# A change to a kernel

A Trainium2 kernel in raw Bass. Each change is traced through the code before it is run; then its result is given, and at the end why.

## The inputs

From the reference program:

~~~python
kernel_name = 'mk_seq_postln_d1_jaxref_r8_d2a42f'
~~~

The reference program's inputs, by name, type and shape:

~~~text
L0_attn_x: float32 [16, 256, 128]
L0_attn_Wq: float32 [128, 128]
L0_attn_Wk: float32 [32, 128]
L0_attn_Wv: float32 [32, 128]
L0_attn_Wg: float32 [32, 128]
L0_attn_Wo: float32 [128, 128]
L0_attn_q_gain: float32 [16]
L0_attn_lambda_param: float32 [16]
L0_ffn_cn_w1: float32 [128, 128]
L0_ffn_cn_b1: float32 [128]
L0_ffn_cn_w2: float32 [128, 64]
L0_ffn_cn_b2: float32 [64]
L0_ffn_cn_w3: float32 [64, 32]
L0_ffn_cn_b3: float32 [32]
L0_ffn_cn_w4: float32 [32, 1]
L0_ffn_cn_b4: float32 [1]
L0_ffn_gc_w1: float32 [128, 64]
L0_ffn_gc_b1: float32 [64]
L0_ffn_gc_w2: float32 [64, 32]
L0_ffn_gc_b2: float32 [32]
L0_ffn_gc_w3: float32 [32, 1]
L0_ffn_gc_b3: float32 [1]
L0_ffn_adaptive_range: float32 [1]
~~~

## The kernel

This version passes the check below. Parts that the changes do not touch are left out, as marked.

~~~python
import concourse.bass as bass
from concourse import mybir
from contextlib import ExitStack
F32 = mybir.dt.float32
BF16 = mybir.dt.bfloat16
I32 = mybir.dt.int32
ALU = mybir.AluOpType
ACT = mybir.ActivationFunctionType
AX = mybir.AxisListType
BATCH, SEQ, DIM = 16, 256, 128
HEADS, G, HD = 16, 4, 8
R = HEADS // G
HALF = HD // 2
T = SEQ // 128
KV = G * HD
QK = DIM + KV
PROJ = DIM + 3 * KV
SLOTS = 8
OUTROW = HALF + 1
PAD = 3 * OUTROW
VWIDTH = PAD + 32
SAFE_GAIN = 8.0
FUTURE = -1e30
CYCLES = 3
TOK = BATCH * SEQ
NEWTON = 2
ROOT_BITS = float(0x5F3759DF)
LN_EPS = 1e-5
TINY = 1e-15
RMS_EPS = 1.1920928955078125e-07
KINDS = [(0, 0), (0, 1), (1, 1)]
DIAGONAL = (0, 2)
PAIRS = G // 2
EDGE = 64
PAST, LATE, EARLY = range(3)
TILES = ([(PAST, s, h) for s in range(2) for h in range(PAIRS)] + [(LATE, s, h) for s in range(2) for h in range(PAIRS)]
         + [(EARLY, None, h) for h in range(PAIRS)])
EARLY_PAD = OUTROW
EARLY_WIDTH = EARLY_PAD + 32
BLOCKS = len(KINDS) * R * 2
def reach(eng, sem, n):
    if not isinstance(n, int) or n > 0:
        eng.wait_ge(sem, n)
def reach_alone(eng, sem, n, zeros_ready):
    eng.wait_ge(zeros_ready, 1)
    reach(eng, sem, n)
def block_kernel(nc, A, out):
    ctx = ExitStack()
    with ctx:
        def sb(name, shape, dt=F32):
            return ctx.enter_context(nc.sbuf_tensor(name, shape, dt))
        def ps(name, shape, dt=F32):
            return ctx.enter_context(nc.psum_tensor(name, shape, dt))
        def sem(name):
            return ctx.enter_context(nc.semaphore(name))
# ... lines 56 to 93 left out
        NQ = T * R * 2 * G
        NK = T * 2 * G
# ... lines 96 to 120 left out
        X0 = sb("X0", [128, TOK])
        xsum = sb("xsum", [128, BATCH])
        X = sb("X", [128, TOK])
        Y = sb("Y", [128, TOK])
        cn_w1 = sb("cn_w1", [128, 128])
# ... lines 126 to 129 left out
        cn_b2 = sb("cn_b2", [128, 1])
# ... lines 131 to 151 left out
        h1 = sb("h1", [128, 4 * 512])
        h2 = sb("h2", [128, 2 * 512])
        h3 = sb("h3", [128, 512])
        coup = sb("coup", [128, 4, 512])
# ... lines 156 to 161 left out
        result = sb("result", [128, 4, 4, DIM])
        S = [ps(f"S{i}", [128, 2, R * 128]) for i in range(2)]
        O = ps("O", [128, R * 128])
        MA = ps("MA", [128, 512])
        MB = ps("MB", [128, 512])
        MC = ps("MC", [128, 512])
        Z_BANKS = (S[0][:, 0, :], S[0][:, 1, :], O[:, :], MC[:, :])
        BACK_BANKS = (S[1][:, 0, :], S[1][:, 1, :], MA[:, :], MB[:, :])
        MB16 = MB[:, :].bitcast(BF16)
        MC16 = MC[:, :].bitcast(BF16)
        names = ("w_proj_loaded trig_gain_loaded ident_future_loaded w_out_loaded ffn_loaded tables_ready zeros_ready biases_halved "
                 "proj_done qkvg_ready gate_ready values_ready early_values_ready "
                 "square_done sum_sq_done sum_eps_done bits_step_done estimate_ready root_step_done rstd_ready turned_done rotated_done roped_done "
                 "part0_done rest1_done part1_done parts_ready gain_step_done bounded_ready "
# ... lines 176 to 178 left out
                 "o_ready o_turned rden_done heads_done heads_turned headsT_ready projected summed_done "
                 "stats_done moments_done var_eps_done ln_rstd_ready x1_ready x1_turned X0_ready xsum_ready "
                 "zeros_done powers_ready w_out_step_done gains_ready g1_done hg1_ready g2_done hg2_ready g3_done tanh_g_ready steady_done ratio_ready first_Y_loaded "
                 "h3_done gelu3_done "
                 "turned_back f_stats_done f_moments_done f_var_done f_rstd_done f_shift_done result_ready").split()
        n_ = {n: sem(n) for n in names}
# ... lines 185 to 187 left out
        exp_done = [sem(f"exp_done_{n}") for n in range(len(TILES))]
        pv_done = [sem(f"pv_done_{m}") for m in range(len(TILES) // 2)]
        h1_done = [sem(f"h1_done{c}") for c in range(2)]
        gelu1_done = [sem(f"gelu1_done{c}") for c in range(2)]
        h2_done = [sem(f"h2_done{c}") for c in range(2)]
        gelu2_done = [sem(f"gelu2_done{c}") for c in range(2)]
        z_done = [sem(f"z_done{j}") for j in range(4)]
        tanh_done = [sem(f"tanh_done{j}") for j in range(4)]
# ... lines 196 to 200 left out
        def batches(eng, step):
            step(0, 0, 0)
            step(1, 1, 0)
            with eng.Fori(1, BATCH // 2 - 1) as i:
                step(eng.snap(i * 2), 0, i)
                step(eng.snap(i * 2 + 1), 1, i)
            step(BATCH - 2, 0, BATCH // 2 - 1)
            step(BATCH - 1, 1, BATCH // 2 - 1)
        def cycles(half_cycle):
            for u in range(2, 2 * CYCLES):
                half_cycle(u, u % 2)
        @block.sync
        def _(sp):
# ... lines 214 to 224 left out
            def load_projected(n, p):
                src = A["xT"][bass.ds(n + 2, 1)].rearrange("o d s -> d (o s)")
                sp.wait_ge(n_["proj_done"], n + 1)
                sp.dma_start(xT_in[p][:, :], src).then_inc(xT_loaded[p], 16)
            def load_residual(n, p):
                res = A["x"][bass.ds(n + 2, 1)].rearrange("o (t p) d -> p (o t) d", p=128)
                sp.wait_ge(n_["summed_done"], n + 1)
                sp.dma_start(x_res[p][:, :, :], res).then_inc(res_loaded[p], 16)
            def swap_halves(src, at, done):
                sp.dma_start(Y[0:64, at], src[64:128, at]).then_inc(done, 16)
                sp.dma_start(Y[64:128, at], src[0:64, at]).then_inc(done, 16)
            def swap_first(start, count):
                at = bass.ds(start, 512)
                to_low, to_high, of_low, of_high = Y[0:64, at], Y[64:128, at], X0[0:64, at], X0[64:128, at]
                sp.wait_ge(n_["X0_ready"], count * 2)
                reach(sp, n_["first_Y_loaded"], (count - 1) * 32)
                sp.dma_start(to_low, of_high).then_inc(n_["first_Y_loaded"], 16)
                sp.dma_start(to_high, of_low).then_inc(n_["first_Y_loaded"], 16)
# ... lines 243 to 280 left out
        def _(pe):
            def project(b, p, half_b):
                reach(pe, n_["qkvg_ready"], b)
                reach(pe, n_["summed_done"], b - 3)
                pe.wait_ge(xT_loaded[p], (half_b + 1) * 16)
                for t in range(T):
                    mm = pe.matmul(MA[:, t * PROJ:(t + 1) * PROJ], xT_in[p][:, t * 128:(t + 1) * 128], w_proj[:, :],
                                   start=True, stop=True)
                mm.then_inc(n_["proj_done"], 1)
            def turn_queries(b, t, parts_in="parts_ready", turned="turned"):
                pe.wait_ge(n_[parts_in], b + 1)
                if t == 1:
                    reach(pe, n_["heads_done"], b - 1)
                bank = (MC16, MB16)[t]
                for n in range(R * 2):
                    u = (t * R * 2 + n) * G
                    mm = pe.transpose(bank[:, n * 128:(n + 1) * 128],
                                      parts[:, u:u + G, :, :].rearrange("p u s d -> p (u s d)"), ident16[:, :])
                mm.then_inc(n_[f"q{t}_{turned}"], 1)
            def turn_keys(b):
                pe.wait_ge(n_["parts_ready"], b + 1)
                pe.wait_ge(n_["q0_ready"], b + 1)
                for n in range(T * 2):
                    u = NQ + n * G
                    mm = pe.transpose(MC16[:, n * 128:(n + 1) * 128],
                                      parts[:, u:u + G, :, :].rearrange("p u s d -> p (u s d)"), ident16[:, :])
                mm.then_inc(n_["k_turned"], 1)
            def group_rows(g):
                return slice(32 * g, 32 * g + 32)
            def blocks_for_maximum(b, p):
# ... lines 311 to 313 left out
                for k, (kt, qt) in enumerate(KINDS):
                    for n in range(R * 2):
# ... lines 316 to 319 left out
                        for g in range(G):
# ... lines 321 to 326 left out
                            if k in DIAGONAL:
                                mm = pe.matmul(cols, ident16[:, :], future16[:, qt, :], start=False, stop=True)
                            mm.then_inc(n_["block_part_done" if g < G - 1 else "block_scored"], 1)
                for t in range(T):
                    turn_queries(b, t, "max_parts_ready", "turned_max")
            def halves(t):
                return slice(EDGE * t, EDGE * t + EDGE)
            def one_edge(rows, n):
                return ident16[rows, rows].rearrange("p (o n) -> p o n", o=1).broadcast_to([EDGE, n, EDGE])
            def past_scores(p, bank, s, h):
                for j in range(2):
                    rows = group_rows(2 * h + j)
                    q = qT[p][rows, 1, :, s, :].rearrange("p r (e n) -> p r e n", e=2)[:, :, ::-1, :]
                    mm = pe.matmul(bank[:, j, :], kT[p][rows, 0, s, :], q, start=True, stop=True)
                return mm
            def late_scores(p, bank, s, h):
                def part(t, keys, masked):
                    for j in range(2):
                        rows = group_rows(2 * h + j)
                        mm = pe.matmul(bank[halves(keys), j, t * 256:(t + 1) * 256], kT[p][rows, t, s, halves(keys)],
                                       qT[p][rows, t, :, s, halves(1 - t)], start=True, stop=not masked)
                    return mm
# ... lines 349 to 371 left out
            def scores(b, p, n, general):
                kind, s, h = TILES[n]
                if n == 0:
                    pe.wait_ge(n_["k_ready"], b + 1)
                    pe.wait_ge(n_["q0_ready_max" if general else "q0_ready"], b + 1)
                    pe.wait_ge(n_["q1_ready_max" if general else "q1_ready"], b + 1)
                if n >= 2:
                    pe.wait_ge(exp_done[n - 2], b + 1)
                else:
                    reach(pe, exp_done[len(TILES) - 2 + n], b)
# ... lines 382 to 389 left out
            def weigh(b, p, m):
                if m == 0:
                    pe.wait_ge(n_["values_ready"], b + 1)
                    reach(pe, n_["o_ready"], b)
                if m == 4:
                    pe.wait_ge(n_["early_values_ready"], b + 1)
                for n in (2 * m, 2 * m + 1):
                    pe.wait_ge(exp_done[n], b + 1)
                s = m % 2
                if m < 2:
                    at = PAD - OUTROW * (2 + s)
                    for g in range(G):
                        mm = pe.matmul(O[32 * g:32 * g + 32, :], values[p][:, 0, g, s, at:at + 32], probs_past[:, s, g, :],
                                       start=m == 0, stop=False)
                elif m < 4:
                    for t in range(T):
                        at = PAD - OUTROW * (2 * t + s)
                        for g in range(G):
                            mm = pe.matmul(O[32 * g:32 * g + 32, :].rearrange("p (r n) -> p r n", r=R)[:, :, EDGE:],
                                           values[p][:, t, g, s, at:at + 32], probs_late[:, s, g, t * 256:(t + 1) * 256],
                                           start=False, stop=False)
                else:
                    for s in range(2):
                        at = EARLY_PAD - OUTROW * s
                        for g in range(G):
                            mm = pe.matmul(O[32 * g:32 * g + 32, :].rearrange("p (r n) -> p r n", r=R)[:, :, 0:EDGE],
                                           early_values[p][:, g, s, at:at + 32], probs_early[:, g, s * 256:(s + 1) * 256],
                                           start=False, stop=s == 1)
                mm.then_inc(pv_done[m], 1)
            def turn_outputs(b):
                pe.wait_ge(n_["o_ready"], b + 1)
                reach(pe, n_["X0_ready"], b)
                for r in range(R):
                    mm = pe.transpose(MB[:, r * 128:(r + 1) * 128], o_sb[:, r * 128:(r + 1) * 128], ident[:, :])
                mm.then_inc(n_["o_turned"], 1)
            def turn_heads(b, projected_more):
                pe.wait_ge(n_["heads_done"], b + 1)
                reach(pe, n_["summed_done"], b)
                if projected_more:
                    pe.wait_ge(n_["qkvg_ready"], b + 4)
                for t in range(T):
                    mm = pe.transpose(MA[:, t * 128:(t + 1) * 128], heads[:, t, :], ident[:, :])
                mm.then_inc(n_["heads_turned"], 1)
            def output_projection(b):
                pe.wait_ge(n_["headsT_ready"], b + 1)
                for t in range(T):
                    mm = pe.matmul(MA[:, t * 128:(t + 1) * 128], headsT[:, t * 128:(t + 1) * 128], w_out[:, :],
                                   start=True, stop=True)
                mm.then_inc(n_["projected"], 1)
            def turn_x1(b, bank=MB):
                pe.wait_ge(n_["x1_ready"], b + 1)
                if bank is not MB:
                    pe.wait_ge(gelu1_done[1], 1)
                for t in range(T):
                    mm = pe.transpose(bank[:, t * 128:(t + 1) * 128], x1[:, t, :], ident[:, :])
                mm.then_inc(n_["x1_turned"], 1)
            def attend(b, p, half_b, general):
                first, second, last = (isinstance(b, int) and b == n for n in (0, 1, BATCH - 1))
                project_more = not last and not (isinstance(b, int) and b == BATCH - 2)
                scores(b, p, 0, general)
                scores(b, p, 1, general)
                if not first:
                    weigh(b - 1, 1 - p, 4)
                scores(b, p, 2, general)
# ... lines 454 to 482 left out
            def attention(general):
                turn_queries(0, 0)
                turn_queries(0, 1)
                turn_keys(0)
                if general:
                    blocks_for_maximum(0, 0)
                pe.wait_ge(n_["w_out_step_done"], 3)
                batches(pe, lambda b, p, half_b: attend(b, p, half_b, general))
# ... lines 491 to 493 left out
            pe.wait_ge(n_["bounded_ready"], 1)
            is_bounded = pe.value_load(bounded[0:1, 0:1], min_val=0, max_val=1)
            with pe.If(is_bounded < 1):
                attention(True)
            with pe.Else():
                attention(False)
            def dense1(u, h, first, c):
                if not first:
                    for j in (2 * c, 2 * c + 1):
                        pe.wait_ge(X_done[j], u - 1)
                if u >= 2 and c == 0:
                    pe.wait_ge(tanh_done[0], u - 1)
                    pe.wait_ge(tanh_done[1], u - 1)
                if u == 1 and c == 0:
                    pe.wait_ge(n_["X0_ready"], 12)
                elif u == 1:
                    pe.wait_ge(n_["X0_ready"], BATCH)
                if u >= 1:
                    pe.wait_ge(gelu1_done[c], u)
                else:
                    pe.wait_ge(exp_done[len(TILES) - 2 + c], BATCH)
                for j in range(2):
                    at = h * 2048 + (2 * c + j) * 512
                    mm = pe.matmul(S[c][:, j, :], cn_w1[:, :], X[:, at:at + 512] if not first else X0[:, at:at + 512],
                                   start=True, stop=True)
                mm.then_inc(h1_done[c], 1)
            def dense2(u, c):
                pe.wait_ge(gelu1_done[c], u + 1)
                bank = MC if u == 0 else MA
                if c == 1:
                    pe.wait_ge(gelu2_done[0], u + 1)
                elif u >= 2:
                    pe.wait_ge(gelu2_done[1], u)
                elif u == 1:
                    pe.wait_ge(n_["summed_done"], BATCH)
                for j in range(2):
                    mm = pe.matmul(bank[64 * j:64 * j + 64, :], cn_w2[:, :], h1[:, (2 * c + j) * 512:(2 * c + j + 1) * 512],
                                   start=True, stop=True)
                mm.then_inc(h2_done[c], 1)
            def dense3(u):
                if u == 1:
                    pe.wait_ge(n_["tanh_g_ready"], 2)
                for c in range(2):
                    pe.wait_ge(gelu2_done[c], u + 1)
                    mm = pe.matmul(MB[64 * c:64 * c + 64, :], cn_w3[:, :], h2[:, c * 512:(c + 1) * 512],
                                   start=True, stop=True)
                mm.then_inc(n_["h3_done"], 1)
            def spread_z(u):
                pe.wait_ge(n_["gelu3_done"], u + 1)
                pe.wait_ge(gelu1_done[0], min(u + 2, 2 * CYCLES))
                if u >= 1:
                    pe.wait_ge(tanh_done[2], u)
                    pe.wait_ge(tanh_done[3], u)
                else:
                    pe.wait_ge(n_["tanh_g_ready"], 1)
                for j in range(4):
                    rows = slice(32 * j, 32 * j + 32)
                    pe.matmul(Z_BANKS[j], cn_w4[rows, :], h3[rows, :], start=True, stop=True).then_inc(z_done[j], 1)
            def global_net(h, layer):
                bank = (O, MB)[h]
                if layer == 1:
                    if h == 1:
                        pe.wait_ge(n_["gelu3_done"], 1)
                    pe.wait_ge(n_["xsum_ready"], 8 * (h + 1))
                    pe.matmul(bank[0:64, 0:8], gc_w1[:, :], xsum[:, 8 * h:8 * h + 8], start=True, stop=True).then_inc(n_["g1_done"], 1)
                elif layer == 2:
                    pe.wait_ge(n_["hg1_ready"], h + 1)
                    pe.matmul(bank[0:32, 0:8], gc_w2[:, :], hg1[:, :], start=True, stop=True).then_inc(n_["g2_done"], 1)
                else:
                    pe.wait_ge(n_["hg2_ready"], h + 1)
                    pe.matmul(bank[:, 0:8], gc_w3[:, :], hg2[:, :], start=True, stop=True).then_inc(n_["g3_done"], 1)
            def half_cycle(u, h):
                dense1(u, h, False, 0)
                dense3(u - 1)
                dense2(u, 0)
                spread_z(u - 1)
                dense1(u, h, False, 1)
                dense2(u, 1)
            def turn_back(f):
                pe.wait_ge(X_done[f % 4], CYCLES * 2 - 1 + f // 4)
                if f >= 4:
                    pe.wait_ge(n_["result_ready"], f - 3)
                elif f < 2:
                    pe.wait_ge(gelu1_done[1], 2 * CYCLES)
                elif f == 2:
                    pe.wait_ge(gelu2_done[1], 2 * CYCLES)
                else:
                    pe.wait_ge(n_["gelu3_done"], 2 * CYCLES)
                bank = BACK_BANKS[f % 4]
                for t in range(4):
                    at = f * 512 + t * 128
                    pe.matmul(bank[:, t * 128:(t + 1) * 128], X0[:, at:at + 128], ident[:, :], start=True, stop=False)
                    mm = pe.matmul(bank[:, t * 128:(t + 1) * 128], X[:, at:at + 128], ident[:, :], start=False, stop=True)
                mm.then_inc(n_["turned_back"], 1)
            last_b = BATCH - 1
            weigh(last_b, last_b % 2, 4)
            turn_x1(last_b - 1)
            pe.wait_ge(n_["ffn_loaded"], 16 * FFN_LOADS)
            dense1(0, 0, True, 0)
            turn_outputs(last_b)
            dense1(0, 0, True, 1)
            turn_heads(last_b, False)
            dense1(1, 1, True, 0)
            output_projection(last_b)
            dense2(0, 0)
            global_net(0, 1)
            dense2(0, 1)
            global_net(0, 2)
            dense3(0)
            turn_x1(last_b, S[1][:, 0, :])
            global_net(0, 3)
            dense2(1, 0)
            spread_z(0)
            dense1(1, 1, True, 1)
            global_net(1, 1)
            dense2(1, 1)
            global_net(1, 2)
            global_net(1, 3)
            cycles(half_cycle)
            dense3(5)
            turn_back(0)
            spread_z(5)
            for f in range(1, 8):
                turn_back(f)
        @block.scalar
        def _(act):
            def copy_projection(b, p):
                act.wait_ge(n_["proj_done"], b + 1)
                reach(act, n_["values_ready"], b - 1)
                act.activation(qkvg[p][:, :, :].rearrange("p t c -> p (t c)"), MA[:, 0:T * PROJ], ACT.Copy)\
                   .then_inc(n_["qkvg_ready"], 1)
            def keep_x1(b, bank=MB):
                at = b * SEQ
                act.wait_ge(n_["x1_turned"], b + 1)
                act.activation(X0[:, bass.ds(at, SEQ)], bank[:, 0:SEQ], ACT.Copy).then_inc(n_["X0_ready"], 1)
            def gate_tanh(b, p):
                act.wait_ge(n_["qkvg_ready"], b + 1)
                act.activation(gate[p][:, :, :], qkvg[p][:, :, QK + KV:PROJ], ACT.Tanh, scale=0.5)\
                   .then_inc(n_["gate_ready"], 1)
            def exponentials(b, n):
                kind, s, h = TILES[n]
                act.wait_ge(scores_done[n], b + 1)
                if n % 2 == 0:
                    reach(act, pv_done[n // 2], b)
                pair = slice(2 * h, 2 * h + 2)
                dst = (probs_early[:, pair, :] if kind == EARLY
                       else (probs_past if kind == PAST else probs_late)[:, s, pair, :])
                act.activation(dst, S[n % 2][:, :, :], ACT.Exp).then_inc(exp_done[n], 1)
            def copy_outputs(b):
                for done in pv_done:
                    act.wait_ge(done, b + 1)
                reach(act, n_["o_turned"], b)
                act.activation(o_sb[:, :], O[:, :], ACT.Copy).then_inc(n_["o_ready"], 1)
            def copy_heads(b):
                act.wait_ge(n_["heads_turned"], b + 1)
                reach(act, n_["projected"], b)
                act.activation(headsT[:, :], MA[:, 0:T * 128], ACT.Copy).then_inc(n_["headsT_ready"], 1)
            def attend(b, p, half_b):
                first, second, last = (isinstance(b, int) and b == n for n in (0, 1, BATCH - 1))
# ... lines 653 to 668 left out
                exponentials(b, 7)
                if not first:
                    copy_heads(b - 1)
                exponentials(b, 8)
# ... lines 673 to 676 left out
            batches(act, attend)
            act.wait_ge(n_["ffn_loaded"], 16 * FFN_LOADS)
            act.mul(cn_b4[:, 1:2], cn_b4[:, 0:1], 0.5)
            act.mul(gc_b3[:, 1:2], gc_b3[:, 0:1], 0.5).then_inc(n_["biases_halved"], 1)
            act.wait_ge(n_["biases_halved"], 1)
            def global_net(h, layer):
                bank = (O, MB)[h]
                act.wait_ge(n_[f"g{layer}_done"], h + 1)
                if layer == 1:
                    act.activation(hg1[:, :], bank[0:64, 0:8], ACT.Gelu, bias=gc_b1[:, :], scale=1.0 / SEQ).then_inc(n_["hg1_ready"], 1)
                elif layer == 2:
                    act.activation(hg2[:, :], bank[0:32, 0:8], ACT.Gelu, bias=gc_b2[:, :]).then_inc(n_["hg2_ready"], 1)
                else:
                    act.activation(tanh_g[:, 8 * h:8 * h + 8], bank[:, 0:8], ACT.Tanh, bias=gc_b3[:, 1:2], scale=0.5)\
                       .then_inc(n_["tanh_g_ready"], 1)
            def gelu1(u, c):
                act.wait_ge(h1_done[c], u + 1)
                if u >= 1:
                    act.wait_ge(h2_done[c], u)
                act.activation(h1[:, c * 1024:(c + 1) * 1024], S[c][:, :, :].rearrange("p s n -> p (s n)"),
                               ACT.Gelu, bias=cn_b1[:, :]).then_inc(gelu1_done[c], 1)
            def coupling_tanh(u, *blocks):
                for j in blocks:
                    act.wait_ge(z_done[j], u + 1)
                    if u >= 1:
                        act.wait_ge(cY_done[j], u)
                    act.activation(coup[:, j, :], Z_BANKS[j], ACT.Tanh, bias=cn_b4[:, 1:2], scale=0.5).then_inc(tanh_done[j], 1)
            def gelu2(u, c):
                act.wait_ge(h2_done[c], u + 1)
                if u >= 1:
                    act.wait_ge(n_["h3_done"], u)
                act.activation(h2[:, c * 512:(c + 1) * 512], (MC if u == 0 else MA)[:, :], ACT.Gelu, bias=cn_b2[:, :])\
                   .then_inc(gelu2_done[c], 1)
            def gelu3(u):
                act.wait_ge(n_["h3_done"], u + 1)
                if u >= 1:
                    for done in z_done:
                        act.wait_ge(done, u)
                act.activation(h3[:, :], MB[:, :], ACT.Gelu, bias=cn_b3[:, :]).then_inc(n_["gelu3_done"], 1)
            def half_cycle(u, h):
                gelu1(u, 0)
                gelu3(u - 1)
                coupling_tanh(u - 1, 0, 1)
                gelu2(u, 0)
                gelu1(u, 1)
                coupling_tanh(u - 1, 2, 3)
                gelu2(u, 1)
            def store_normalized(f):
                act.wait_ge(n_["f_shift_done"], f + 1)
                if f >= 4:
                    act.wait_ge(stored[f % 4], 16)
                bank = BACK_BANKS[f % 4]
                for t in range(4):
                    a = act.activation(result[:, f % 4, t, :], bank[:, t * 128:(t + 1) * 128], ACT.Identity,
                                       bias=f_shift[:, f, t:t + 1], scale=f_rstd[:, f, t:t + 1])
                a.then_inc(n_["result_ready"], 1)
            copy_outputs(BATCH - 1)
            keep_x1(BATCH - 2)
            gelu1(0, 0)
            gelu1(0, 1)
            copy_heads(BATCH - 1)
            gelu2(0, 0)
            gelu1(1, 0)
            global_net(0, 1)
            gelu2(0, 1)
            global_net(0, 2)
            gelu3(0)
            keep_x1(BATCH - 1, S[1][:, 0, :])
            global_net(0, 3)
            coupling_tanh(0, 0, 1)
            gelu2(1, 0)
            gelu1(1, 1)
            coupling_tanh(0, 2)
            global_net(1, 1)
            coupling_tanh(0, 3)
            gelu2(1, 1)
            global_net(1, 2)
            global_net(1, 3)
            cycles(half_cycle)
            gelu3(5)
            coupling_tanh(5, 0, 1, 2, 3)
            for f in range(8):
                store_normalized(f)
        @block.vector
        def _(dve):
            dve.memset(ln_eps[:, :], LN_EPS)
            dve.memset(one_half[:, :], 1.5)
            for t in range(T):
                for rows in range(T):
                    dve.memset(own_half[EDGE * rows:EDGE * rows + EDGE, t, :, :], 1.0 if rows == t else 0.0)
            dve.memset(minus_half[:, :], -0.5).then_inc(n_["powers_ready"], 1)
            dve.wait_ge(n_["zeros_done"], 1)
# ... lines 769 to 773 left out
            SCALE, ROOT = HALF ** -0.5 * HD ** 0.5, HD ** 0.5
# ... lines 775 to 813 left out
            def normalize_queries(b):
                dve.wait_ge(n_["rotated_done"], b + 1)
                dve.wait_ge(n_["rstd_ready"], b + 1)
                for t in range(T):
                    for lo, hi, at, n in ((0, HEADS, t * R * 2 * G, R * 2), (HEADS, HEADS + G, NQ + t * 2 * G, 2)):
                        last = dve.tensor_tensor(
                            roped[:, at:at + n * G, :].rearrange("p (n g) d -> p g n d", g=G),
                            rotated[:, t, lo * HD:hi * HD].rearrange("p (g n d) -> p g n d", g=G, d=HALF),
                            rstd[:, t, lo:hi, :].rearrange("p h s -> p (h s)").rearrange("p (g n o) -> p g n o", g=G, o=1)
                            .broadcast_to([128, G, n, HALF]), ALU.mult)
                last.then_inc(n_["roped_done"], 1)
            def split(b):
                def slots(lo, n, a, b_, src):
                    dst = parts[:, a:b_, lo:lo + n, :]
                    src = src[:, a:b_, :].rearrange("p u (o d) -> p u o d", o=1)
                    return dst, (src.broadcast_to([128, b_ - a, n, HALF]) if n > 1 else src)
                N = NQ + NK
# ... lines 831 to 845 left out
            def gate_values(b, p):
                dve.wait_ge(n_["gate_ready"], b + 1)
                dve.scalar_tensor_tensor(out=values[p][:, :, :, :, PAD:PAD + HALF].rearrange("p t g s d -> p t (g s) d"),
                                         in0=gate[p][:, :, :].rearrange("p t (n d) -> p t n d", d=HALF), scalar=1.0,
                                         in1=qkvg[p][:, :, QK:QK + KV].rearrange("p t (n d) -> p t n d", d=HALF),
                                         op0=ALU.add, op1=ALU.mult)\
                   .then_inc(n_["values_ready"], 1)
            def copy_queries(b, p, t, suffix=""):
                dve.wait_ge(n_[f"q{t}_turned{suffix}"], b + 1)
                dve.tensor_copy(qT[p][:, t, :, :, :].rearrange("p r s n -> p (r s n)"), (MC16, MB16)[t][:, :])\
                   .then_inc(n_[f"q{t}_ready{suffix}"], 1)
            def copy_keys(b, p):
                dve.wait_ge(n_["k_turned"], b + 1)
                dve.tensor_copy(kT[p][:, :, :, :].rearrange("p t s n -> p (t s n)"), MC16[:, 0:T * 2 * 128])\
                   .then_inc(n_["k_ready"], 1)
# ... lines 861 to 885 left out
            def normalize_heads(b):
                turned_o = MB[:, :].rearrange("p (n c) -> p n c", c=32)[:, :, 0:4 * OUTROW]\
                    .rearrange("p n (w c) -> p n w c", c=OUTROW)
                dve.wait_ge(n_["o_turned"], b + 1)
                dve.reciprocal(rden[:, :, :], turned_o[:, :, :, HALF]).then_inc(n_["rden_done"], 1)
                dve.wait_ge(n_["rden_done"], b + 1)
                for t in range(T):
                    last = dve.tensor_tensor(
                        heads[:, t, :].rearrange("p (n s d) -> p n s d", s=2, d=HALF),
                        turned_o[:, :, 2 * t:2 * t + 2, 0:HALF],
                        rden[:, :, 2 * t:2 * t + 2].rearrange("p n (s o) -> p n s o", o=1).broadcast_to([128, R * G, 2, HALF]),
                        ALU.mult)
                last.then_inc(n_["heads_done"], 1)
            def add_residual(b, p, half_b):
                dve.wait_ge(n_["projected"], b + 1)
                dve.wait_ge(res_loaded[p], (half_b + 1) * 16)
                dve.tensor_tensor(summed[:, :, :].rearrange("p t d -> p (t d)"), MA[:, 0:T * 128],
                                  x_res[p][:, :, :].rearrange("p t d -> p (t d)"), ALU.add).then_inc(n_["summed_done"], 1)
                dve.wait_ge(n_["summed_done"], b + 1)
                for t in range(T):
                    last = dve.bn_stats(stats[:, t, :], summed[:, t, :])
                last.then_inc(n_["stats_done"], 1)
                reach_alone(dve, n_["stats_done"], b + 1, n_["zeros_ready"])
                for t in range(T):
                    last = dve.bn_aggr(moments[:, t, :], stats[:, t, :])
                last.then_inc(n_["moments_done"], 1)
            def normalize(b):
                dve.wait_ge(n_["ln_rstd_ready"], b + 1)
                reach(dve, n_["x1_turned"], b)
                for t in range(T):
                    last = dve.tensor_scalar(x1[:, t, :], summed[:, t, :], moments[:, t, 0:1], ln_rstd[:, t:t + 1],
                                             ALU.subtract, ALU.mult)
                last.then_inc(n_["x1_ready"], 1)
            def sum_x1(b):
                at = b * SEQ
                reach_alone(dve, n_["X0_ready"], b + 1, n_["zeros_ready"])
                dve.tensor_reduce(xsum[:, bass.ds(b, 1)], X0[:, bass.ds(at, SEQ)], AX.X, ALU.add).then_inc(n_["xsum_ready"], 1)
            def attend(b, p, half_b, general):
                first, second, last = (isinstance(b, int) and b == n for n in (0, 1, BATCH - 1))
# ... lines 925 to 969 left out
            def attention(general):
                gate_values(0, 0)
                normalize_queries(0)
                split(0)
                rotate(1, 1)
                copy_queries(0, 0, 0)
                copy_queries(0, 0, 1)
                copy_keys(0, 0)
                if general:
                    subtract_maximum(0, 0)
                normalize_queries(1)
                split(1)
                batches(dve, lambda b, p, half_b: attend(b, p, half_b, general))
# ... lines 983 to 985 left out
            with dve.Else():
                attention(False)
            def coupling_gains():
                dve.wait_ge(n_["ffn_loaded"], 16 * FFN_LOADS)
                dve.tensor_scalar(global_gain[:, :], arange_in[:, :], 0.7, None, ALU.mult)
                dve.tensor_scalar(gain_raw[:, :], arange_in[:, :], 0.3, None, ALU.mult).then_inc(n_["gains_ready"], 1)
                dve.wait_ge(n_["gains_ready"], 1)
                dve.tensor_scalar(gain_tiny[:, :], gain_raw[:, :], gain_raw[:, :], TINY * TINY, ALU.mult, ALU.is_lt).then_inc(n_["gains_ready"], 1)
                dve.wait_ge(n_["gains_ready"], 2)
                dve.scalar_tensor_tensor(out=gain_kept[:, :], in0=gain_tiny[:, :], scalar=2 * TINY, in1=gain_raw[:, :],
                                         op0=ALU.mult, op1=ALU.add).then_inc(n_["gains_ready"], 1)
                dve.wait_ge(n_["gains_ready"], 3)
                dve.tensor_tensor(local_gain[:, :], gain_kept[:, :], turn_sign[:, :], ALU.mult)
                dve.reciprocal(gain_inverse[:, :], gain_kept[:, :]).then_inc(n_["gains_ready"], 1)
            def steady_ratio(h):
                at = slice(8 * h, 8 * h + 8)
                dve.wait_ge(n_["gains_ready"], 4)
                dve.wait_ge(n_["tanh_g_ready"], h + 1)
                dve.tensor_scalar(steady[:, at], tanh_g[:, at], global_gain[:, :], 0.1, ALU.mult, ALU.add).then_inc(n_["steady_done"], 1)
                dve.wait_ge(n_["steady_done"], h + 1)
                dve.tensor_scalar(ratio[:, at], steady[:, at], gain_inverse[:, :], None, ALU.mult).then_inc(n_["ratio_ready"], 1)
            def add_turned(u, h, j):
                at = h * 2048 + j * 512
                old = X0 if u < 2 else X
                dve.wait_ge(n_["ratio_ready"], h + 1)
                dve.wait_ge(tanh_done[j], u + 1)
                if u < 2:
                    dve.wait_ge(n_["first_Y_loaded"], 32 * (4 * h + j + 1))
# ... lines 1014 to 1024 left out
            def half_cycle(u, h):
                for j in range(4):
                    add_turned(u, h, j)
                    if u == 5:
                        shift_of(j)
                        stats_of(j + 1)
                if u == 4:
                    stats_of(0)
            def stats_of(f):
                dve.wait_ge(n_["turned_back"], f + 1)
                bank = BACK_BANKS[f % 4]
                for t in range(4):
                    last = dve.bn_stats(f_stats[:, f, t, :], bank[:, t * 128:(t + 1) * 128])
                last.then_inc(n_["f_stats_done"], 1)
                dve.wait_ge(n_["f_stats_done"], f + 1)
                for t in range(4):
                    last = dve.bn_aggr(f_mom[:, f, t, :], f_stats[:, f, t, :])
                last.then_inc(n_["f_moments_done"], 1)
            def shift_of(f):
                dve.wait_ge(n_["f_rstd_done"], f + 1)
                dve.scalar_tensor_tensor(out=f_shift[:, f, :], in0=f_mom[:, f, :, 0], scalar=-1.0, in1=f_rstd[:, f, :],
                                         op0=ALU.mult, op1=ALU.mult).then_inc(n_["f_shift_done"], 1)
            last_b = BATCH - 1
            normalize(last_b - 1)
            coupling_gains()
            normalize_heads(last_b)
            sum_x1(last_b - 1)
            add_residual(last_b, 1, BATCH // 2 - 1)
            normalize(last_b)
            sum_x1(last_b)
            steady_ratio(0)
            half_cycle(0, 0)
# ... lines 1057 to 1074 left out
            def root(count, mean, eps, shifted, sem_in, sem_mid, out_, sem_out):
                n = shifted.shape[-1]
                pool.wait_ge(sem_in, count)
                pool.tensor_tensor(shifted, mean, eps[:, 0:n], ALU.add).then_inc(sem_mid, 1)
                pool.wait_ge(sem_mid, count)
                pool.tensor_tensor(out_, shifted, minus_half[:, 0:n], ALU.pow).then_inc(sem_out, 1)
# ... lines 1081 to 1102 left out
            def early_copy(b, p):
                pool.wait_ge(n_["values_ready"], b + 1)
                reach(pool, pv_done[4], b - 1)
                for t in range(T):
                    at = EARLY_PAD + 2 * OUTROW * t
                    last = pool.tensor_tensor(early_values[p][:, :, :, at:at + HALF].rearrange("p g s d -> p (g s) d"),
                                              values[p][:, t, :, :, PAD:PAD + HALF].rearrange("p g s d -> p (g s) d"),
                                              own_half[:, t, :, :], ALU.mult)
                last.then_inc(n_["early_values_ready"], 1)
            def attend(b, p, half_b):
                first, last = (isinstance(b, int) and b == n for n in (0, BATCH - 1))
                refine_more = not last and not (isinstance(b, int) and b == BATCH - 2)
                if refine_more:
                    refine(b + 3)
                if not last:
                    early_copy(b + 1, 1 - p)
                if not first:
                    root(b, moments[:, :, 1], ln_eps, var_eps[:, :], n_["moments_done"], n_["var_eps_done"],
                         ln_rstd[:, :], n_["ln_rstd_ready"])
# ... lines 1122 to 1134 left out
FFN_LOADS = 17
ORDER = list(range(128)) + list(range(192, 256)) + list(range(128, 192))
# ... lines 1137 to 1152 left out
def kernel(**inputs):
# ... lines 1154 to 1156 left out
    I = {k.replace("L0_attn_", "").replace("L0_ffn_", ""): np.asarray(v) for k, v in inputs.items()}
    x = I["x"]
    woT = np.transpose(I["Wo"]).reshape(G, R, 2, HALF, DIM).transpose(1, 0, 2, 3, 4)
    def by_head(a):
        return np.broadcast_to(a.reshape(G, R).T[:, :, None, None], (R, G, 2, HALF)).reshape(128, 1)
    def both(half):
        return np.broadcast_to(woT[:, :, half:half + 1], (R, G, 2, HALF, DIM)).reshape(128, DIM)
    col = lambda a, n: np.tile(a.reshape(-1, 1), (n, 1))
    arrays = dict(
# ... lines 1166 to 1169 left out
        cn_w1=I["cn_w1"], cn_w2=I["cn_w2"], cn_w3=I["cn_w3"], cn_w4=np.broadcast_to(np.tile(I["cn_w4"].reshape(32, 1), (4, 1)), (128, 128)),
# ... lines 1171 to 1176 left out
    aps = {k: nc.dram_tensor(f"in_{k}", v.shape, mybir.dt.from_np(v.dtype), kind="ExternalInput").ap()
           for k, v in arrays.items()}
    out = nc.dram_tensor("out", (TOK, DIM), F32, kind="ExternalOutput").ap()
# ... lines 1180 to 1183 left out
~~~

## The check

Each version is built for the chip and then run in the instruction-level simulator with its race detector on. The run must end, and the outputs must be finite and agree with the reference within bounds. A version can fail by a data race, a semaphore race, a deadlock, NaN or inf, wrong values, a read of memory that it has not written, or a refusal by the build. The simulator fills memory that was never written with NaN and refuses most reads of bytes that still belong to an earlier tile.

## Change 1, to the kernel above

~~~diff
--- before.py
+++ after.py
@@ -165,8 +165,10 @@
         MA = ps("MA", [128, 512])
         MB = ps("MB", [128, 512])
         MC = ps("MC", [128, 512])
-        Z_BANKS = (S[0][:, 0, :], S[0][:, 1, :], O[:, :], MC[:, :])
-        BACK_BANKS = (S[1][:, 0, :], S[1][:, 1, :], MA[:, :], MB[:, :])
+        Z_BANKS = (O[:, :], MC[:, :], O[:, :], MC[:, :])
+        BACK_BANKS = (S[0][:, 0, :], S[0][:, 1, :], S[1][:, 0, :], S[1][:, 1, :])
+        GLOBAL_BANKS = (O, S[0][:, 0, :])
+        H2_BANKS = ((MC, MB), (MA, MB))
         MB16 = MB[:, :].bitcast(BF16)
         MC16 = MC[:, :].bitcast(BF16)
         names = ("w_proj_loaded trig_gain_loaded ident_future_loaded w_out_loaded ffn_loaded tables_ready zeros_ready biases_halved "
@@ -418,7 +420,7 @@
                 mm.then_inc(pv_done[m], 1)
             def turn_outputs(b):
                 pe.wait_ge(n_["o_ready"], b + 1)
-                reach(pe, n_["X0_ready"], b)
+                reach(pe, n_["X0_ready"], b if not isinstance(b, int) or b < BATCH - 1 else b - 1)
                 for r in range(R):
                     mm = pe.transpose(MB[:, r * 128:(r + 1) * 128], o_sb[:, r * 128:(r + 1) * 128], ident[:, :])
                 mm.then_inc(n_["o_turned"], 1)
@@ -438,8 +440,6 @@
                 mm.then_inc(n_["projected"], 1)
             def turn_x1(b, bank=MB):
                 pe.wait_ge(n_["x1_ready"], b + 1)
-                if bank is not MB:
-                    pe.wait_ge(gelu1_done[1], 1)
                 for t in range(T):
                     mm = pe.transpose(bank[:, t * 128:(t + 1) * 128], x1[:, t, :], ident[:, :])
                 mm.then_inc(n_["x1_turned"], 1)
@@ -497,63 +497,64 @@
                 attention(True)
             with pe.Else():
                 attention(False)
-            def dense1(u, h, first, c):
-                if not first:
-                    for j in (2 * c, 2 * c + 1):
+            def dense1(u, h, first, *blocks):
+                for j in blocks:
+                    c = j // 2
+                    if j % 2 == 0:
+                        if u >= 1:
+                            pe.wait_ge(gelu1_done[c], u)
+                        else:
+                            pe.wait_ge(exp_done[len(TILES) - 2 + c], BATCH)
+                    if not first:
                         pe.wait_ge(X_done[j], u - 1)
-                if u >= 2 and c == 0:
-                    pe.wait_ge(tanh_done[0], u - 1)
-                    pe.wait_ge(tanh_done[1], u - 1)
-                if u == 1 and c == 0:
-                    pe.wait_ge(n_["X0_ready"], 12)
-                elif u == 1:
-                    pe.wait_ge(n_["X0_ready"], BATCH)
-                if u >= 1:
-                    pe.wait_ge(gelu1_done[c], u)
-                else:
-                    pe.wait_ge(exp_done[len(TILES) - 2 + c], BATCH)
-                for j in range(2):
-                    at = h * 2048 + (2 * c + j) * 512
-                    mm = pe.matmul(S[c][:, j, :], cn_w1[:, :], X[:, at:at + 512] if not first else X0[:, at:at + 512],
+                    elif u == 1:
+                        pe.wait_ge(n_["X0_ready"], (10, 12, BATCH, BATCH)[j])
+                    if u == 2 and j == 0:
+                        pe.wait_ge(n_["tanh_g_ready"], 2)
+                    at = h * 2048 + j * 512
+                    mm = pe.matmul(S[c][:, j % 2, :], cn_w1[:, :], X[:, at:at + 512] if not first else X0[:, at:at + 512],
                                    start=True, stop=True)
-                mm.then_inc(h1_done[c], 1)
+                    if j % 2 == 1:
+                        mm.then_inc(h1_done[c], 1)
             def dense2(u, c):
                 pe.wait_ge(gelu1_done[c], u + 1)
-                bank = MC if u == 0 else MA
+                bank = H2_BANKS[min(u, 1)][c]
                 if c == 1:
-                    pe.wait_ge(gelu2_done[0], u + 1)
+                    reach(pe, n_["gelu3_done"], u)
                 elif u >= 2:
-                    pe.wait_ge(gelu2_done[1], u)
+                    pe.wait_ge(gelu2_done[0], u)
                 elif u == 1:
                     pe.wait_ge(n_["summed_done"], BATCH)
+                else:
+                    pe.wait_ge(n_["X0_ready"], BATCH - 1)
                 for j in range(2):
                     mm = pe.matmul(bank[64 * j:64 * j + 64, :], cn_w2[:, :], h1[:, (2 * c + j) * 512:(2 * c + j + 1) * 512],
                                    start=True, stop=True)
                 mm.then_inc(h2_done[c], 1)
             def dense3(u):
-                if u == 1:
-                    pe.wait_ge(n_["tanh_g_ready"], 2)
                 for c in range(2):
                     pe.wait_ge(gelu2_done[c], u + 1)
+                for c in range(2):
                     mm = pe.matmul(MB[64 * c:64 * c + 64, :], cn_w3[:, :], h2[:, c * 512:(c + 1) * 512],
                                    start=True, stop=True)
                 mm.then_inc(n_["h3_done"], 1)
-            def spread_z(u):
-                pe.wait_ge(n_["gelu3_done"], u + 1)
-                pe.wait_ge(gelu1_done[0], min(u + 2, 2 * CYCLES))
-                if u >= 1:
-                    pe.wait_ge(tanh_done[2], u)
-                    pe.wait_ge(tanh_done[3], u)
-                else:
-                    pe.wait_ge(n_["tanh_g_ready"], 1)
-                for j in range(4):
+            def spread_z(u, *blocks):
+                for j in blocks:
+                    if j == 0:
+                        pe.wait_ge(n_["gelu3_done"], u + 1)
+                        if u == 0:
+                            pe.wait_ge(n_["tanh_g_ready"], 1)
+                    if j >= 2:
+                        pe.wait_ge(tanh_done[j - 2], u + 1)
+                    elif u >= 1:
+                        pe.wait_ge(tanh_done[j + 2], u)
                     rows = slice(32 * j, 32 * j + 32)
                     pe.matmul(Z_BANKS[j], cn_w4[rows, :], h3[rows, :], start=True, stop=True).then_inc(z_done[j], 1)
             def global_net(h, layer):
-                bank = (O, MB)[h]
+                bank = GLOBAL_BANKS[h]
                 if layer == 1:
                     if h == 1:
-                        pe.wait_ge(n_["gelu3_done"], 1)
+                        pe.wait_ge(gelu1_done[0], 2)
                     pe.wait_ge(n_["xsum_ready"], 8 * (h + 1))
                     pe.matmul(bank[0:64, 0:8], gc_w1[:, :], xsum[:, 8 * h:8 * h + 8], start=True, stop=True).then_inc(n_["g1_done"], 1)
                 elif layer == 2:
@@ -565,20 +566,18 @@
             def half_cycle(u, h):
                 dense1(u, h, False, 0)
                 dense3(u - 1)
+                dense1(u, h, False, 1)
+                spread_z(u - 1, 0, 1)
+                dense1(u, h, False, 2, 3)
+                spread_z(u - 1, 2, 3)
                 dense2(u, 0)
-                spread_z(u - 1)
-                dense1(u, h, False, 1)
                 dense2(u, 1)
             def turn_back(f):
                 pe.wait_ge(X_done[f % 4], CYCLES * 2 - 1 + f // 4)
                 if f >= 4:
                     pe.wait_ge(n_["result_ready"], f - 3)
-                elif f < 2:
-                    pe.wait_ge(gelu1_done[1], 2 * CYCLES)
-                elif f == 2:
-                    pe.wait_ge(gelu2_done[1], 2 * CYCLES)
                 else:
-                    pe.wait_ge(n_["gelu3_done"], 2 * CYCLES)
+                    pe.wait_ge(gelu1_done[f // 2], 2 * CYCLES)
                 bank = BACK_BANKS[f % 4]
                 for t in range(4):
                     at = f * 512 + t * 128
@@ -587,33 +586,36 @@
                 mm.then_inc(n_["turned_back"], 1)
             last_b = BATCH - 1
             weigh(last_b, last_b % 2, 4)
-            turn_x1(last_b - 1)
             pe.wait_ge(n_["ffn_loaded"], 16 * FFN_LOADS)
-            dense1(0, 0, True, 0)
+            dense1(0, 0, True, 0, 1)
             turn_outputs(last_b)
-            dense1(0, 0, True, 1)
+            turn_x1(last_b - 1, MC)
+            dense1(0, 0, True, 2, 3)
             turn_heads(last_b, False)
-            dense1(1, 1, True, 0)
+            dense1(1, 1, True, 0, 1)
             output_projection(last_b)
             dense2(0, 0)
+            dense2(0, 1)
             global_net(0, 1)
-            dense2(0, 1)
+            turn_x1(last_b, S[1][:, 0, :])
             global_net(0, 2)
             dense3(0)
-            turn_x1(last_b, S[1][:, 0, :])
             global_net(0, 3)
+            spread_z(0, 0, 1)
+            dense1(1, 1, True, 2, 3)
+            global_net(1, 1)
+            spread_z(0, 2, 3)
+            global_net(1, 2)
             dense2(1, 0)
-            spread_z(0)
-            dense1(1, 1, True, 1)
-            global_net(1, 1)
+            global_net(1, 3)
             dense2(1, 1)
-            global_net(1, 2)
-            global_net(1, 3)
             cycles(half_cycle)
             dense3(5)
             turn_back(0)
-            spread_z(5)
-            for f in range(1, 8):
+            spread_z(5, 0, 1)
+            turn_back(1)
+            spread_z(5, 2, 3)
+            for f in range(2, 8):
                 turn_back(f)
         @block.scalar
         def _(act):
@@ -680,7 +682,7 @@
             act.mul(gc_b3[:, 1:2], gc_b3[:, 0:1], 0.5).then_inc(n_["biases_halved"], 1)
             act.wait_ge(n_["biases_halved"], 1)
             def global_net(h, layer):
-                bank = (O, MB)[h]
+                bank = GLOBAL_BANKS[h]
                 act.wait_ge(n_[f"g{layer}_done"], h + 1)
                 if layer == 1:
                     act.activation(hg1[:, :], bank[0:64, 0:8], ACT.Gelu, bias=gc_b1[:, :], scale=1.0 / SEQ).then_inc(n_["hg1_ready"], 1)
@@ -705,7 +707,7 @@
                 act.wait_ge(h2_done[c], u + 1)
                 if u >= 1:
                     act.wait_ge(n_["h3_done"], u)
-                act.activation(h2[:, c * 512:(c + 1) * 512], (MC if u == 0 else MA)[:, :], ACT.Gelu, bias=cn_b2[:, :])\
+                act.activation(h2[:, c * 512:(c + 1) * 512], H2_BANKS[min(u, 1)][c][:, :], ACT.Gelu, bias=cn_b2[:, :])\
                    .then_inc(gelu2_done[c], 1)
             def gelu3(u):
                 act.wait_ge(n_["h3_done"], u + 1)
@@ -714,12 +716,13 @@
                         act.wait_ge(done, u)
                 act.activation(h3[:, :], MB[:, :], ACT.Gelu, bias=cn_b3[:, :]).then_inc(n_["gelu3_done"], 1)
             def half_cycle(u, h):
+                gelu3(u - 1)
                 gelu1(u, 0)
-                gelu3(u - 1)
                 coupling_tanh(u - 1, 0, 1)
+                gelu1(u, 1)
+                coupling_tanh(u - 1, 2)
                 gelu2(u, 0)
-                gelu1(u, 1)
-                coupling_tanh(u - 1, 2, 3)
+                coupling_tanh(u - 1, 3)
                 gelu2(u, 1)
             def store_normalized(f):
                 act.wait_ge(n_["f_shift_done"], f + 1)
@@ -731,27 +734,27 @@
                                        bias=f_shift[:, f, t:t + 1], scale=f_rstd[:, f, t:t + 1])
                 a.then_inc(n_["result_ready"], 1)
             copy_outputs(BATCH - 1)
-            keep_x1(BATCH - 2)
             gelu1(0, 0)
+            keep_x1(BATCH - 2, MC)
             gelu1(0, 1)
             copy_heads(BATCH - 1)
+            gelu1(1, 0)
             gelu2(0, 0)
-            gelu1(1, 0)
+            gelu2(0, 1)
             global_net(0, 1)
-            gelu2(0, 1)
+            keep_x1(BATCH - 1, S[1][:, 0, :])
             global_net(0, 2)
             gelu3(0)
-            keep_x1(BATCH - 1, S[1][:, 0, :])
             global_net(0, 3)
             coupling_tanh(0, 0, 1)
+            gelu1(1, 1)
+            global_net(1, 1)
+            coupling_tanh(0, 2)
+            global_net(1, 2)
             gelu2(1, 0)
-            gelu1(1, 1)
-            coupling_tanh(0, 2)
-            global_net(1, 1)
             coupling_tanh(0, 3)
+            global_net(1, 3)
             gelu2(1, 1)
-            global_net(1, 2)
-            global_net(1, 3)
             cycles(half_cycle)
             gelu3(5)
             coupling_tanh(5, 0, 1, 2, 3)
@@ -1045,8 +1048,8 @@
                 dve.scalar_tensor_tensor(out=f_shift[:, f, :], in0=f_mom[:, f, :, 0], scalar=-1.0, in1=f_rstd[:, f, :],
                                          op0=ALU.mult, op1=ALU.mult).then_inc(n_["f_shift_done"], 1)
             last_b = BATCH - 1
+            coupling_gains()
             normalize(last_b - 1)
-            coupling_gains()
             normalize_heads(last_b)
             sum_x1(last_b - 1)
             add_residual(last_b, 1, BATCH // 2 - 1)
~~~

### Trace

1. Hunks in order.
- Bank tables: Z_BANKS becomes O, MC, O, MC. BACK_BANKS becomes the four S banks. GLOBAL_BANKS is O and S[0][:,0]. H2_BANKS is (MC, MB) for u=0 and (MA, MB) later.
- turn_outputs(15) now waits X0_ready 14.
- turn_x1 loses its gelu1_done[1] wait.
- dense1 goes per block. dense2, spread_z and the PE global_net get new waits and banks; dense3 has its waits changed.
- PE half_cycle, turn_back and the PE tail are reordered.
- ACT global_net and gelu2 take the new banks. ACT half_cycle and tail are reordered.
- DVE runs coupling_gains before normalize(14).

2. Is MB free at turn_outputs(15)? turn_x1(14) now goes to MC. turn_outputs(14) already needed X0_ready 14, so keep_x1(13) had left MB. Its own result is read by normalize_heads(14), whose heads_done 15 is awaited by turn_heads(14). ACT's printed `copy_heads(b - 1)` in the last attend requires that turn. The lowered wait to 14 matches the move, since X0_ready 15 is now produced after this turn.

3. MC for turn_x1(14, MC): its last readers are copy_queries and copy_keys for batch 15. scores(15, 0) waits k_ready 16, q0_ready 16 or the max form. `keep_x1(BATCH - 2, MC)` reads the same bank. dense2(0,0) overwrites MC only after `pe.wait_ge(n_["X0_ready"], BATCH - 1)`, which is 15. Ordered.

4. dense2(0,1) writes MB with `reach(pe, n_["gelu3_done"], 0)`, which is no wait. Who still reads MB? Only normalize_heads(15). turn_heads(15), earlier on PE, waits heads_done 16. dense3(0) then overwrites MB after both gelu2_done reach 1; the split loop puts both waits before either matmul, so gelu2(0,1) has left MB.

5. turn_x1(15) into S[1][:,0] lost its explicit wait. dense1(0, blocks 2,3) filled that bank and gelu1(0,1) reads it. dense2(0,1) precedes turn_x1 on PE and waits gelu1_done[1] ≥ 1. The next write, dense1(1, j=2), waits gelu1_done[1] ≥ 1 and X0_ready 16, the latter after keep_x1(15).

6. dense1(1) ranges: j=0 reads columns 2048..2559, batches 8 and 9, waits 10. j=1 reads batches 10 and 11, waits 12. j=2 and 3 read batches 12..15, wait 16. For u=0, columns 0..2047 are batches 0..7, already covered by the X0_ready 14 seen for turn_outputs(14). These values fit.

7. O and MC as Z banks, u=0.
- z0 to O: copy_outputs(15) is over by o_ready 16. Global net 0 used O last, and `tanh_g_ready, 1` covers its reader.
- z1 to MC: gelu2(0,0) read MC, and dense3(0) waited gelu2_done[0] ≥ 1.
- z2 to O waits tanh_done[0] ≥ 1. z3 to MC waits tanh_done[1] ≥ 1.
- For u=1, z0 waits tanh_done[2] ≥ 1 and z1 waits tanh_done[3] ≥ 1. For u=5 the waits are 5, 5, then tanh_done[0], [1] ≥ 6.
- Matmuls of different row tiles sharing a bank may not overlap, as the Trainium skill's PSUM page says. z0 and z2 share O but have a tanh between them, and z1 and z3 likewise in MC.

8. Global net 1 in S[0][:,0]: the layer 1 matmul waits gelu1_done[0] ≥ 2, so gelu1(1,0) has read S[0]. xsum_ready 16 comes from sum_x1(15), which runs before steady_ratio(0) on DVE. Layers 2 and 3 follow hg1_ready and hg2_ready 2. The next writer of the bank is dense1(2, j=0), which waits `tanh_g_ready, 2`. GLOBAL_BANKS[1] is a 2-D view, and `bank[0:64, 0:8]` slices it legally.
For hg1: ACT overwrites it after g1_done 2. PE matmuls complete in program order by the TensorE page, so g2 of net 0 had finished reading.

9. MA and MB in the cycles.
- dense2(1,0) to MA: summed_done 16 closes add_residual(15).
- dense2(1,1) to MB: gelu3_done ≥ 1.
- u=2: MA waits gelu2_done[0] ≥ 2; MB waits gelu3_done ≥ 2; dense3(1) had waited gelu2_done[1] ≥ 2 before reusing MB.
- u=5: gelu2_done[0] ≥ 5, gelu3_done ≥ 5, and dense3(5) waits 6 and 6.
Each writer of MB alternates with its reader.

10. SBUF reuse: h1 by gelu1(u,c) waits h2_done[c] ≥ u. h2 by gelu2 waits h3_done ≥ u. h3 by gelu3(u) waits all z_done ≥ u. coup waits cY_done. None was removed. dense1(u,j) reads X after X_done[j] ≥ u-1, the same count as before; the overwrite by add_turned(u) sits behind tanh_done[j] ≥ u+1, which descends from all four dense1(u) blocks through dense3(u).

11. Does the tail deadlock? ACT walk:
- copy_outputs(15); gelu1(0,0); keep_x1(14) needs PE turn_x1(14), which needs o_ready 16 and x1_ready 15.
- gelu1(0,1); copy_heads(15) needs heads_turned, from DVE normalize_heads(15) after o_turned 16.
- gelu1(1,0) needs h1_done[0] 2 and h2_done[0] 1; PE reaches dense2(0,0) after headsT_ready 16, already given.
- gelu2(0,0), gelu2(0,1), global 1, keep_x1(15) match dense2, dense2, global 1, turn_x1(15) on PE.
- global 2, gelu3(0), global 3, tanh 0 and 1 match PE.
- gelu1(1,1), global(1,1), tanh 2, global(1,2), gelu2(1,0), tanh 3, global(1,3), gelu2(1,1): PE has dense1(1;2,3), global(1,1), z2 and z3, global(1,2), dense2(1,0), global(1,3), dense2(1,1). Every PE wait on ACT names an ACT item already earlier in ACT order; summed_done 16 and xsum_ready 16 come from DVE, before steady_ratio(0).
No cycle.

12. Half cycle u=2. PE: dense1 j0, dense3(1), j1, z0 and z1, j2 and j3, z2 and z3, dense2 twice. ACT: gelu3(1), gelu1(2,0), tanh 0,1, gelu1(2,1), tanh 2, gelu2(2,0), tanh 3, gelu2(2,1). dense2(2,0) needs gelu1_done[0] 3, before gelu2(2,0) on ACT. z2 and z3 need tanh_done 2, given before. X_done[j] ≥ 1 needs tanh_done[j] 1. At u=5, X_done[j] ≥ 4 needs tanh of u=3, all issued in half cycle 4. Clear.

13. Ending. turn_back(0) waits X_done[0] 5 and gelu1_done[0] 6. DVE stats_of(0) follows add_turned(4,0,3), which uses tanh(4,3) from half cycle 5. Then z0 and z1, turn_back(1) with X_done[1] 5, then z2 and z3 on tanh_done 6. DVE add_turned(5,1,0) needs only z0; stats_of(1) needs turned_back 2, issued before z2. turn_back(2) and (3) use S[1] after gelu1_done[1] 6. turn_back(4) waits result_ready 1, from ACT after its four tanhs, and X_done[0] 6. No loop.

14. coupling_gains before normalize(14): could ffn_loaded depend on x1 of batch 14? ACT already waited ffn_loaded before keep_x1(14), so X0_ready 15 could not feed it. The SP issue lines are partly left out. Its engine operands are unchanged.

15. The add_turned body and attend bodies are partly left out; printed lines show no Z bank in them. The riskiest new access is dense2(0,1) into MB without its own wait, closed by `pe.wait_ge(n_["heads_done"], b + 1)` in turn_heads(15). No fault was found, so the forecast is a pass.

Verdict before the run: it passes the check (chance of passing: 88 in 100).

### Result

The version passed the check. It also gave the right result on a Trainium2 chip.

## Why change 1 passed

A near version failed with a data race:

~~~text
PsumBankConflict: PSUM bank conflict (core 0): PE WRITE(MB) and the earlier Activation READ(MB) both use PSUM bank 6, partitions 0-31, and nothing orders them: the earlier instruction is Activation instruction #261 and engine PE is only synchronized with Activation instructions through #260.
Prior Instruction I-5100 : ACT Activation wait:S[h3_done]>=1 out=[dt.float32@h2_set+512:[[1024, 128], [1, 512]]] in=[dt.float32@MB_set:[[512, 128], [1, 512]], dt.float32@cn_b2_set:[[1, 128], [1, 1]], 1, 0] func=ActivationFunctionType.Gelu  update:S[gelu2_done1]++1
[cut]
~~~

From that version to this one:

~~~diff
--- before.py
+++ after.py
@@ -509,7 +509,5 @@
                         pe.wait_ge(X_done[j], u - 1)
                     elif u == 1:
-                        pe.wait_ge(n_["X0_ready"], 8 + 2 * j + 2 if j < 2 else BATCH)
-                    if u == 1 and j == 2:
-                        pe.wait_ge(n_["X0_ready"], BATCH)
+                        pe.wait_ge(n_["X0_ready"], (10, 12, BATCH, BATCH)[j])
                     if u == 2 and j == 0:
                         pe.wait_ge(n_["tanh_g_ready"], 2)
@@ -537,4 +535,5 @@
                 for c in range(2):
                     pe.wait_ge(gelu2_done[c], u + 1)
+                for c in range(2):
                     mm = pe.matmul(MB[64 * c:64 * c + 64, :], cn_w3[:, :], h2[:, c * 512:(c + 1) * 512],
                                    start=True, stop=True)
~~~

The change moves the second layer-2 bank onto the bank that `dense3` writes: `H2_BANKS = ((MC, MB), (MA, MB))`. So `gelu2(u, 1)` reads all 128 partitions of MB, and `dense3(u)` next overwrites MB. What keeps this right is the second `for c in range(2):`: both waits `pe.wait_ge(gelu2_done[c], u + 1)` now come before the first matmul.

In the near version the matmul for c=0, into MB rows 0 to 63, followed only the wait on `gelu2_done[0]`. The message names the reader: a Gelu from MB that waits `h3_done>=1` and increments `gelu2_done1`, which is `gelu2(1, 1)`. The writer is then `dense3(1)` in `half_cycle(2, 0)`. PE was synchronized through #260. That fits `global_net(1, 3)`, just before the reader on Activation and awaited by `pe.wait_ge(n_["tanh_g_ready"], 2)`.

`dense3(0)` was covered even there, because `global_net(0, 2)` on PE waits for an activation issued after `gelu2(0, 1)`. The interleaved loop was harmless in the original kernel, since `gelu2` read MC or MA. The rule, an ordering per bank and quadrant, comes from the message and agrees with the skill's PSUM page.

The trace in hindsight. The forecast was right. Step 4 decided it: "the split loop puts both waits before either matmul". Step 9 applies the same line to `dense3(1)`, the near version's failing writer, through `gelu2_done[1]` ≥ 2. Step 15 ranked `dense2(0,1)` into MB as the riskiest access; the near run puts the fragile one at `dense3(1)`, though the line cited for `dense2(0,1)` does close it. Steps 2, 3 and 6 lean on calls in the partly left-out `attend` and `scores`, steps 10 and 15 on the unseen part of `add_turned`, and step 14 on unseen SP lines. The pass settles those doubts for the simulator, and the separate chip run gave the right result.

To carry over. When a change makes a consumer read the PSUM bank that the next producer overwrites in several matmuls, check that the waits for every reader of the whole bank precede the first matmul. A wait per part does not cover a reader later than the one it names.
